# A change to a kernel

A Trainium2 kernel in Tile. Each change is traced through the code before it is run; then its result is given, and at the end why.

## The kernel

This version passes the check below.

~~~python
from contextlib import ExitStack
import concourse.bass as bass
import concourse.tile as tile
from concourse import mybir
from concourse._compat import with_exitstack
from concourse.bass import ts
from concourse.masks import make_identity
F32 = mybir.dt.float32
BF16 = mybir.dt.bfloat16
AF = mybir.ActivationFunctionType
ALU = mybir.AluOpType
AX = mybir.AxisListType
P = 128
GROUP = 512
BPG = GROUP // P
BAND = 8
QBLK = 16
AHEAD = 2
EPS = 1e-5
SIXTH = 1.0 / 6.0
@with_exitstack
def preln_xpos_retention_fp4_ffn_kernel(
    ctx: ExitStack,
    tc: tile.TileContext,
    x: bass.AP,
    w_q: bass.AP,
    w_k: bass.AP,
    w_v: bass.AP,
    w_gate: bass.AP,
    w_up: bass.AP,
    w_down: bass.AP,
    rope: bass.AP,
    decay: bass.AP,
    out: bass.AP,
):
    nc = tc.nc
    B, L, H = x.shape
    F = w_gate.shape[0]
    HC = H // P
    NB = L // P
    NG = L // GROUP
    FH = F // 2
    FC = -(-F // P)
    WR = 88
    WC = F // WR
    cpool = ctx.enter_context(tc.tile_pool(name="consts", bufs=1))
    act_p = ctx.enter_context(tc.tile_pool(name="acts", bufs=4))
    prob_p = ctx.enter_context(tc.tile_pool(name="probs", bufs=2))
    ffn_p = ctx.enter_context(tc.tile_pool(name="ffn", bufs=2))
    small = ctx.enter_context(tc.tile_pool(name="small", bufs=4))
    ps_s = ctx.enter_context(tc.tile_pool(name="ps_s", bufs=2, space=bass.MemoryType.PSUM))
    ps_t = ctx.enter_context(tc.tile_pool(name="ps_t", bufs=2, space=bass.MemoryType.PSUM))
    ps_m = ctx.enter_context(tc.tile_pool(name="ps_m", bufs=2, space=bass.MemoryType.PSUM))
    x_tiles = {}
    def load_x(b, g):
        if b >= B:
            return
        t = act_p.tile([P, BPG, H], F32, tag="x", bufs=5, name=f"x_{b}_{g}")
        nc.sync.dma_start(
            t, x[b, g * GROUP : (g + 1) * GROUP, :].rearrange("(c p) d -> p c d", p=P)
        )
        x_tiles[b, g] = t
    load_x(0, 0)
    ident = cpool.tile([P, P], F32, name="ident")
    make_identity(nc, ident)
    neg_half = cpool.tile([P, BPG], F32, name="neg_half")
    nc.gpsimd.memset(neg_half, -0.5)
    w_pair = {}
    for name, src in (("q", w_q), ("k", w_k)):
        raw = prob_p.tile([P, L], F32, tag="p", name=f"w{name}_raw")[:, : HC * H]
        raw = raw.rearrange("p (c d) -> p c d", c=HC)
        nc.sync.dma_start(raw, src.rearrange("(c p) d -> p c d", p=P))
        t = cpool.tile([P, HC, 2, H // 2], F32, name=f"w{name}_pair")
        for half in range(2):
            nc.vector.tensor_copy(t[:, :, half, :], raw[:, :, half::2])
        w_pair[name] = t
    wv_sb = cpool.tile([P, HC, H], F32, name="wv_sb")
    nc.sync.dma_start(wv_sb, w_v.rearrange("(c p) d -> p c d", p=P))
    rope_sb = cpool.tile([P, 4, L], F32, name="rope_sb")
    for g in range(NG):
        nc.sync.dma_start(
            rope_sb[:, :, ts(g, GROUP)],
            rope[:, :, g * GROUP : (g + 1) * GROUP].rearrange("t p l -> p t l"),
        )
        if g + 1 < NG:
            load_x(0, g + 1)
    decay_sb = cpool.tile([P, 2 * BAND + 1, P], F32, name="decay_sb")
    nc.sync.dma_start(decay_sb, decay)
    wg_t = cpool.tile([P, HC, F], F32, name="wg_t")
    wu_t = cpool.tile([P, HC, F], F32, name="wu_t")
    wd_t = cpool.tile([P, FC, H], F32, name="wd_t")
    def layernorm_scale(mv, n, name):
        r = small.tile([P, BPG], F32, tag="rstd", name=f"rstd_{name}")
        nc.vector.tensor_scalar(r[:, :n], mv[:, :n, 1], EPS, None, ALU.add)
        nc.gpsimd.tensor_tensor(r[:, :n], r[:, :n], neg_half[:, :n], ALU.pow)
        return r
    def fp4_normalize(t, rows, n, name):
        nb = n // QBLK
        v = t[:rows, :n]
        v3 = v.rearrange("p (k e) -> p k e", e=QBLK)
        amax = small.tile([P, F // QBLK], F32, tag="amax", bufs=2, name=f"amax_{name}")[:rows, :nb]
        y = small.tile([P, F // QBLK], F32, tag="sixth", bufs=2, name=f"sixth_{name}")[:rows, :nb]
        res = small.tile([P, F // QBLK], F32, tag="res", bufs=2, name=f"res_{name}")[:rows, :nb]
        scale = small.tile([P, F // QBLK], F32, tag="scale", name=f"scale_{name}")[:rows, :nb]
        inv = small.tile([P, F // QBLK], F32, tag="inv", bufs=2, name=f"inv_{name}")[:rows, :nb]
        nc.vector.tensor_reduce(amax, v3, AX.X, ALU.max, apply_absolute_value=True)
        nc.vector.tensor_scalar(y, amax, SIXTH, None, ALU.mult)
        nc.vector.scalar_tensor_tensor(res, y, -4.0, amax, ALU.mult, ALU.add)
        nc.vector.scalar_tensor_tensor(res, y, -2.0, res, ALU.mult, ALU.add)
        nc.vector.scalar_tensor_tensor(scale, res, SIXTH, y, ALU.mult, ALU.add)
        nc.vector.tensor_scalar(scale, scale, 1e-12, None, ALU.max)
        nc.vector.reciprocal(inv, scale)
        nc.gpsimd.tensor_tensor(
            v3, v3, inv.unsqueeze(2).broadcast_to([rows, nb, QBLK]), ALU.mult
        )
        mag = ffn_p.tile([P, F], F32, tag="mag", name=f"mag_{name}")[:rows, :n]
        sgn = ffn_p.tile([P, F], BF16, tag="sgn", name=f"sgn_{name}")[:rows, :n]
        nc.scalar.activation(mag, v, AF.Abs)
        nc.scalar.activation(sgn, v, AF.Sign)
        return v3, mag, sgn, scale, name
    def fp4_round(v3, mag, sgn, scale, name):
        rows, nb, _ = v3.shape
        n = nb * QBLK
        lo = ffn_p.tile([P, F], BF16, tag="lo", bufs=1, name=f"lo_{name}")[:rows, :n]
        hi = ffn_p.tile([P, F], BF16, tag="hi", name=f"hi_{name}")[:rows, :n]
        nc.vector.tensor_scalar(hi, mag, 5.0, 2.0, ALU.is_gt, ALU.mult)
        for mid in (3.5, 2.5):
            nc.vector.scalar_tensor_tensor(hi, mag, mid, hi, ALU.is_gt, ALU.add)
        nc.vector.tensor_scalar(lo, mag, 1.75, None, ALU.is_gt)
        for mid in (1.25, 0.75, 0.25):
            nc.vector.scalar_tensor_tensor(lo, mag, mid, lo, ALU.is_gt, ALU.add)
        nc.vector.scalar_tensor_tensor(hi, lo, 0.5, hi, ALU.mult, ALU.add)
        nc.gpsimd.tensor_tensor(hi, hi, sgn, ALU.mult)
        nc.gpsimd.tensor_tensor(
            v3,
            hi.rearrange("p (k e) -> p k e", e=QBLK),
            scale.unsqueeze(2).broadcast_to([rows, nb, QBLK]),
            ALU.mult,
        )
    def ffn_weights():
        for name, src, dst in (("g", w_gate, wg_t), ("u", w_up, wu_t)):
            raw = prob_p.tile([P, L], F32, tag="p", name=f"w{name}_rows")
            nc.sync.dma_start(
                raw[:WR, : WC * H].rearrange("p (c k) -> p c k", c=WC),
                src.rearrange("(c p) k -> p c k", p=WR),
            )
            for c2 in range(WC // 2):
                fp4_round(*fp4_normalize(raw[:, c2 * 2 * H : (c2 + 1) * 2 * H], WR, 2 * H, f"w{name}{c2}"))
                pt = ps_t.tile([P, 512], F32, tag="t", name=f"pt_w{name}{c2}")
                for kc in range(HC):
                    for j in range(2):
                        nc.tensor.transpose(
                            pt[:, (kc * 2 + j) * WR : (kc * 2 + j + 1) * WR],
                            raw[:WR, (c2 * 2 + j) * H + kc * P : (c2 * 2 + j) * H + (kc + 1) * P],
                            ident[:WR, :WR],
                        )
                nc.scalar.copy(
                    dst[:, :, c2 * 2 * WR : (c2 + 1) * 2 * WR],
                    pt[:, : HC * 2 * WR].rearrange("p (k r) -> p k r", k=HC),
                )
        raw = prob_p.tile([P, L], F32, tag="p", name="wd_rows")
        nc.sync.dma_start(
            raw[:, : HC * F].rearrange("p (c k) -> p c k", c=HC),
            w_down.rearrange("(c p) k -> p c k", p=P),
        )
        for c in range(HC):
            fp4_round(*fp4_normalize(raw[:, c * F : (c + 1) * F], P, F, f"wd{c}"))
        for fc in range(FC):
            w = min(P, F - fc * P)
            pt = ps_t.tile([P, 512], F32, tag="t", name=f"pt_wd{fc}")
            for c in range(HC):
                nc.tensor.transpose(
                    pt[:w, ts(c, P)], raw[:, c * F + fc * P : c * F + fc * P + w], ident
                )
            nc.scalar.copy(wd_t[:w, fc, :], pt[:w, :H])
    qt, kt, vt = {}, {}, {}
    def project(b, g):
        xt = x_tiles[b, g]
        mv = small.tile([P, BPG, 2], F32, tag="mv4", bufs=2, name=f"mv_{b}_{g}")
        for c in range(BPG):
            st = small.tile([P, 6], F32, tag="st", name=f"st_{b}_{g}_{c}")
            nc.vector.bn_stats(st, xt[:, c, :])
            nc.vector.bn_aggr(mv[:, c, :], st)
        rstd = layernorm_scale(mv, BPG, f"a{b}_{g}")
        xn_t = act_p.tile([P, HC, GROUP], F32, tag="xn_t", bufs=2, name=f"xnt_{b}_{g}")
        for c2 in range(BPG // 2):
            pt = ps_t.tile([P, HC, 2, P], F32, tag="t", name=f"pt_x_{b}_{g}_{c2}")
            for j in range(2):
                c = c2 * 2 + j
                xn = ffn_p.tile([P, H], F32, tag="xn", bufs=1, name=f"xn_{b}_{g}_{c}")
                nc.vector.tensor_scalar(
                    xn, xt[:, c, :], mv[:, c, 0:1], rstd[:, c : c + 1], ALU.subtract, ALU.mult
                )
                for hc in range(HC):
                    nc.tensor.transpose(pt[:, hc, j, :], xn[:, ts(hc, P)], ident)
            nc.scalar.copy(
                xn_t[:, :, c2 * 2 * P : (c2 + 1) * 2 * P], pt.rearrange("p h j t -> p h (j t)")
            )
        for name, dst, row in (("q", qt, 0), ("k", kt, 2)):
            cos = rope_sb[:, row, ts(g, GROUP)]
            sin = rope_sb[:, row + 1, ts(g, GROUP)]
            pp = ps_s.tile([P, 2, GROUP], F32, tag="s", name=f"pp_{name}_{b}_{g}")
            for half in range(2):
                for hc in range(HC):
                    nc.tensor.matmul(
                        pp[:, half, :],
                        w_pair[name][:, hc, half, :],
                        xn_t[:, hc, :],
                        start=(hc == 0),
                        stop=(hc == HC - 1),
                    )
            t = act_p.tile([P, 2, GROUP], F32, tag=f"{name}t", name=f"{name}t_{b}_{g}")
            for half, (op, other) in enumerate(((ALU.subtract, 1), (ALU.add, 0))):
                rot = act_p.tile([P, GROUP], F32, tag="rot", bufs=2, name=f"rot_{name}{half}_{b}_{g}")
                nc.vector.tensor_tensor(t[:, half, :], pp[:, half, :], cos, ALU.mult)
                nc.vector.tensor_tensor(rot, pp[:, other, :], sin, ALU.mult)
                nc.gpsimd.tensor_tensor(t[:, half, :], t[:, half, :], rot, op)
            dst[b, g] = t
        v = act_p.tile([P, BPG, H], F32, tag="vt", name=f"v_{b}_{g}")
        for c2 in range(BPG // 2):
            pv = ps_m.tile([P, 2, H], F32, tag="m", name=f"pv_{b}_{g}_{c2}")
            for j in range(2):
                for hc in range(HC):
                    nc.tensor.matmul(
                        pv[:, j, :],
                        xn_t[:, hc, ts(c2 * 2 + j, P)],
                        wv_sb[:, hc, :],
                        start=(hc == 0),
                        stop=(hc == HC - 1),
                    )
            nc.scalar.copy(v[:, c2 * 2 : (c2 + 1) * 2, :], pv)
        vt[b, g] = v
    raw_scores, prob = {}, {}
    def scores(n):
        b, i = divmod(n, NB)
        q = qt[b, i // BPG]
        pss = []
        m2 = small.tile([P, 2], F32, tag="m2", name=f"m2_{n}")
        for half in range(2):
            ps = ps_s.tile([P, 2, GROUP], F32, tag="s", name=f"s_{n}_{half}")
            for dc in range(2):
                for j in range(2):
                    nc.tensor.matmul(
                        ps[:, j, :],
                        q[:, dc, ts(i % BPG, P)],
                        kt[b, half * 2 + j][:, dc, :],
                        start=(dc == 0),
                        stop=(dc == 1),
                    )
            nc.vector.tensor_reduce(m2[:, half : half + 1], ps, AX.XY, ALU.max)
            pss.append(ps)
        nmax = small.tile([P, 1], F32, tag="nmax", name=f"nmax_{n}")
        nc.vector.tensor_reduce(nmax, m2, AX.X, ALU.max, negate=True)
        raw_scores[n] = (pss, nmax)
    def exponentials(n):
        pss, nmax = raw_scores.pop(n)
        pr = prob_p.tile([P, L], F32, tag="p", name=f"p_{n}")
        sums = small.tile([P, 2], F32, tag="sums", name=f"sums_{n}")
        for half in range(2):
            nc.scalar.activation(
                pr[:, half * 2 * GROUP : (half + 1) * 2 * GROUP],
                pss[half].rearrange("p j k -> p (j k)"),
                AF.Exp,
                bias=nmax,
                accum_out=sums[:, half : half + 1],
            )
        prob[n] = (pr, sums)
    mid = {}
    turned = {}
    def chunks_of(n):
        i = n % NB
        lo, hi = max(0, i - BAND), min(NB - 1, i + BAND)
        return [range(j, min(j + BPG, hi + 1)) for j in range(lo, hi + 1, BPG)]
    def turn_p(n, c):
        chunks, pr = chunks_of(n), prob[n][0]
        if c >= len(chunks):
            return
        pt = ps_t.tile([P, BPG, P], F32, tag="t", name=f"pt_p_{n}_{c}")
        for j, k in enumerate(chunks[c]):
            nc.tensor.transpose(pt[:, j, :], pr[:, ts(k, P)], ident)
        p_t = prob_p.tile([P, BPG, P], F32, tag="p_t", bufs=4, name=f"p_t_{n}_{c}")
        d0, w = chunks[c][0] - n % NB + BAND, len(chunks[c])
        nc.vector.tensor_tensor(
            p_t[:, :w, :], pt[:, :w, :], decay_sb[:, d0 : d0 + w, :], ALU.mult
        )
        turned[n, c] = p_t
    def attend(n):
        b, i = divmod(n, NB)
        chunks = chunks_of(n)
        po = ps_m.tile([P, H], F32, tag="m", name=f"o_{n}")
        for c, keys in enumerate(chunks):
            turn_p(n, c + AHEAD)
            p_t = turned.pop((n, c))
            for j, k in enumerate(keys):
                nc.tensor.matmul(
                    po,
                    p_t[:, j, :],
                    vt[b, k // BPG][:, k % BPG, :],
                    start=(k == chunks[0][0]),
                    stop=(k == chunks[-1][-1]),
                )
        _, sums = prob.pop(n)
        rs = small.tile([P, 1], F32, tag="rs", name=f"rs_{n}")
        nc.vector.tensor_tensor(rs, sums[:, 0:1], sums[:, 1:2], ALU.add)
        nc.vector.reciprocal(rs, rs)
        x1 = ffn_p.tile([P, H], F32, tag="x1", bufs=4, name=f"x1_{n}")
        nc.vector.scalar_tensor_tensor(
            x1, po, rs, x_tiles[b, i // BPG][:, i % BPG, :], ALU.mult, ALU.add
        )
        st = small.tile([P, 6], F32, tag="st", name=f"st2_{n}")
        mv = small.tile([P, 1, 2], F32, tag="mv1", bufs=2, name=f"mv2_{n}")
        nc.vector.bn_stats(st, x1)
        nc.vector.bn_aggr(mv[:, 0, :], st)
        rstd = layernorm_scale(mv, 1, f"f{n}")
        xq = ffn_p.tile([P, H], F32, tag="xq", name=f"xq_{n}")
        nc.vector.tensor_scalar(xq, x1, mv[:, 0, 0:1], rstd[:, 0:1], ALU.subtract, ALU.mult)
        mid[n] = (x1, xq)
        return fp4_normalize(xq, P, H, f"x{n}")
    hid = {}
    def turn_xq(n):
        x1, xq = mid.pop(n)
        pt = ps_t.tile([P, HC, P], F32, tag="t", name=f"pt_xq_{n}")
        for hc in range(HC):
            nc.tensor.transpose(pt[:, hc, :], xq[:, ts(hc, P)], ident)
        xq_t = ffn_p.tile([P, HC, P], F32, tag="xq_t", bufs=1, name=f"xq_t_{n}")
        nc.scalar.copy(xq_t, pt)
        mid[n] = (x1, xq_t)
    def gate_up(n):
        x1, xq_t = mid.pop(n)
        pss = []
        for what, w in (("gate", wg_t), ("up", wu_t)):
            ps = ps_s.tile([P, 2, GROUP], F32, tag="s", name=f"{what}_{n}")
            for hc in range(HC):
                for half in range(2):
                    nc.tensor.matmul(
                        ps[:, half, :FH],
                        xq_t[:, hc, :],
                        w[:, hc, ts(half, FH)],
                        start=(hc == 0),
                        stop=(hc == HC - 1),
                    )
            pss.append(ps[:, :, :FH])
        sl = ffn_p.tile([P, 2, FH], F32, tag="silu", bufs=1, name=f"silu_{n}")
        nc.scalar.activation(sl, pss[0], AF.Silu)
        h = ffn_p.tile([P, F], F32, tag="h", name=f"h_{n}")
        nc.vector.tensor_tensor(h.rearrange("p (j f) -> p j f", j=2), pss[1], sl, ALU.mult)
        hid[n] = (x1, h)
        return fp4_normalize(h, P, F, f"h{n}")
    def turn_h(n):
        x1, h = hid.pop(n)
        h_t = ffn_p.tile([P, FC, P], F32, tag="h_t", bufs=1, name=f"h_t_{n}")
        for f0 in range(0, FC, 4):
            nf = min(4, FC - f0)
            pt = ps_t.tile([P, 4, P], F32, tag="t", name=f"pt_h_{n}_{f0}")
            full = 0
            for j in range(nf):
                w = min(P, F - (f0 + j) * P)
                full += w == P
                nc.tensor.transpose(
                    pt[:w, j, :], h[:, (f0 + j) * P : (f0 + j) * P + w], ident
                )
            nc.scalar.copy(h_t[:, f0 : f0 + full, :], pt[:, :full, :])
            if full < nf:
                w = F - (FC - 1) * P
                nc.scalar.copy(h_t[:w, FC - 1, :], pt[:w, nf - 1, :])
        hid[n] = (x1, h_t)
    def down(n):
        b, i = divmod(n, NB)
        x1, h_t = hid.pop(n)
        pd = ps_m.tile([P, H], F32, tag="m", name=f"d_{n}")
        for fc in range(FC):
            w = min(P, F - fc * P)
            nc.tensor.matmul(
                pd, h_t[:w, fc, :], wd_t[:w, fc, :], start=(fc == 0), stop=(fc == FC - 1)
            )
        o = ffn_p.tile([P, H], F32, tag="o", name=f"out_{n}")
        nc.vector.tensor_tensor(o, pd, x1, ALU.add)
        nc.sync.dma_start(out[b, ts(i, P), :], o)
    total = B * NB
    def feed_forward(n, more, halves):
        if 0 <= n - 3 < total:
            turn_h(n - 3)
        if 0 <= n - 2 < total:
            halves.append(gate_up(n - 2))
        more(1)
        for half in halves:
            fp4_round(*half)
        more(2)
        if 0 <= n - 3 < total:
            down(n - 3)
        more(3)
    for n in range(total + 3):
        b, i = divmod(n, NB)
        if n < total and i == 0:
            if n:
                for c in range(AHEAD):
                    turn_p(n - 1, c)
                turn_xq(n - 2)
            halves = [attend(n - 1)] if n else []
            project(b, 0)
            feed_forward(n, lambda g: project(b, g), halves)
            load_x(b + 1, 0)
            scores(n)
            exponentials(n)
            if n == 0:
                ffn_weights()
            continue
        if n - 1 < total:
            for c in range(AHEAD):
                turn_p(n - 1, c)
        if n < total:
            scores(n)
        if 0 <= n - 2 < total:
            turn_xq(n - 2)
        if n < total:
            exponentials(n)
        halves = []
        if n - 1 < total:
            halves.append(attend(n - 1))
            bp, ip = divmod(n - 1, NB)
            if ip % BPG == BPG - 1 and ip // BPG + 1 < NG:
                load_x(bp + 1, ip // BPG + 1)
        feed_forward(n, lambda g: None, halves)
def _rope_tables(np, L, D):
    f4 = np.float32
    half = D // 2
    at = np.arange(L, dtype=f4)
    base = ((np.arange(0, D, 2, dtype=f4) + f4(0.4 * D)) / f4(1.4 * D)).astype(np.float64)
    power = (at / f4(512.0)).astype(np.float64)
    scale = (base[:, None] ** power[None, :]).astype(f4)
    expo = (np.arange(half, dtype=f4) / f4(half)).astype(np.float64)
    inv_freq = f4(1.0) / (10000.0**expo).astype(f4)
    angle = (inv_freq[:, None] * at[None, :]).astype(np.float64)
    cos, sin = np.cos(angle).astype(f4), np.sin(angle).astype(f4)
    inverse = f4(1.0) / scale
    return np.ascontiguousarray(np.stack([cos * scale, sin * scale, cos * inverse, sin * inverse]))
def _decay_blocks(np):
    at = np.arange(P)
    away = np.arange(-BAND, BAND + 1) * P
    d = np.abs(away[None, :, None] + at[:, None, None] - at[None, None, :])
    return (np.float64(np.float32(0.9)) ** d).astype(np.float32)
_INS = [
    "L0_attn_X", "L0_attn_W_Q", "L0_attn_W_K", "L0_attn_W_V",
    "L0_ffn_w_gate", "L0_ffn_w_up", "L0_ffn_w_down",
]
def kernel(**inputs):
    import numpy as _np
    import concourse.bacc as _bacc
    from concourse.bass_utils import run_bass_kernel_spmd as _run
    nc = _bacc.Bacc("TRN2", target_bir_lowering=False, num_devices=1)
    given = {name: _np.ascontiguousarray(inputs[name]) for name in _INS}
    shape = given["L0_attn_X"].shape
    given["rope"] = _rope_tables(_np, shape[1], shape[2])
    given["decay"] = _decay_blocks(_np)
    arrays, args = {}, []
    for name, a in given.items():
        arrays[f"in_{name}_dram"] = a
        args.append(
            nc.dram_tensor(f"in_{name}_dram", a.shape, mybir.dt.from_np(a.dtype), kind="ExternalInput").ap()
        )
    args.append(nc.dram_tensor("out_0_dram", shape, F32, kind="ExternalOutput").ap())
    with tile.TileContext(nc) as tc:
        preln_xpos_retention_fp4_ffn_kernel(tc, *args)
    r = _run(nc, [arrays], core_ids=[0])
    return r.results[0]["out_0_dram"]
~~~

## The check

Each version is built for the chip and then run in the instruction-level simulator with its race detector on. The run must end, and the outputs must be finite and agree with the reference within bounds. A version can fail by a data race, a semaphore race, a deadlock, NaN or inf, wrong values, a read of memory that it has not written, or a refusal by the build. The simulator fills memory that was never written with NaN and refuses most reads of bytes that still belong to an earlier tile. Tile gives a tile its slot at its first write; tiles of one tag take their slots in the order in which the code first writes them, while other ready work may be reordered; a deadlock over slots is found when the kernel is built.

## Change 1, to the kernel above

~~~diff
--- before.py
+++ after.py
@@ -51,16 +51,23 @@
     ps_s = ctx.enter_context(tc.tile_pool(name="ps_s", bufs=2, space=bass.MemoryType.PSUM))
     ps_t = ctx.enter_context(tc.tile_pool(name="ps_t", bufs=2, space=bass.MemoryType.PSUM))
     ps_m = ctx.enter_context(tc.tile_pool(name="ps_m", bufs=2, space=bass.MemoryType.PSUM))
-    x_tiles = {}
-    def load_x(b, g):
-        if b >= B:
+    groups, residual = {}, {}
+    def load_group(k):
+        if k >= B * NG:
             return
-        t = act_p.tile([P, BPG, H], F32, tag="x", bufs=5, name=f"x_{b}_{g}")
-        nc.sync.dma_start(
-            t, x[b, g * GROUP : (g + 1) * GROUP, :].rearrange("(c p) d -> p c d", p=P)
-        )
-        x_tiles[b, g] = t
-    load_x(0, 0)
+        b, g = divmod(k, NG)
+        at = slice(g * GROUP, (g + 1) * GROUP)
+        xt = act_p.tile([P, BPG, H], F32, tag="x", bufs=2, name=f"x_{k}")
+        nc.sync.dma_start(xt, x[b, at, :].rearrange("(c p) d -> p c d", p=P))
+        tables = act_p.tile([P, 4, GROUP], F32, tag="rope", bufs=2, name=f"rope_{k}")
+        nc.sync.dma_start(tables, rope[:, :, at].rearrange("t p l -> p t l"))
+        groups[k] = (xt, tables)
+    def load_residual(n):
+        b, i = divmod(n, NB)
+        t = act_p.tile([P, H], F32, tag="xr", bufs=3, name=f"xr_{n}")
+        nc.sync.dma_start(t, x[b, ts(i, P), :])
+        residual[n] = t
+    load_group(0)
     ident = cpool.tile([P, P], F32, name="ident")
     make_identity(nc, ident)
     neg_half = cpool.tile([P, BPG], F32, name="neg_half")
@@ -76,14 +83,7 @@
         w_pair[name] = t
     wv_sb = cpool.tile([P, HC, H], F32, name="wv_sb")
     nc.sync.dma_start(wv_sb, w_v.rearrange("(c p) d -> p c d", p=P))
-    rope_sb = cpool.tile([P, 4, L], F32, name="rope_sb")
-    for g in range(NG):
-        nc.sync.dma_start(
-            rope_sb[:, :, ts(g, GROUP)],
-            rope[:, :, g * GROUP : (g + 1) * GROUP].rearrange("t p l -> p t l"),
-        )
-        if g + 1 < NG:
-            load_x(0, g + 1)
+    load_group(1)
     decay_sb = cpool.tile([P, 2 * BAND + 1, P], F32, name="decay_sb")
     nc.sync.dma_start(decay_sb, decay)
     wg_t = cpool.tile([P, HC, F], F32, name="wg_t")
@@ -174,20 +174,21 @@
                 )
             nc.scalar.copy(wd_t[:w, fc, :], pt[:w, :H])
     qt, kt, vt = {}, {}, {}
-    def project(b, g):
-        xt = x_tiles[b, g]
-        mv = small.tile([P, BPG, 2], F32, tag="mv4", bufs=2, name=f"mv_{b}_{g}")
+    normed = {}
+    def normalize(k):
+        xt = groups[k][0]
+        mv = small.tile([P, BPG, 2], F32, tag="mv4", bufs=2, name=f"mv_{k}")
         for c in range(BPG):
-            st = small.tile([P, 6], F32, tag="st", name=f"st_{b}_{g}_{c}")
+            st = small.tile([P, 6], F32, tag="st", name=f"st_{k}_{c}")
             nc.vector.bn_stats(st, xt[:, c, :])
             nc.vector.bn_aggr(mv[:, c, :], st)
-        rstd = layernorm_scale(mv, BPG, f"a{b}_{g}")
-        xn_t = act_p.tile([P, HC, GROUP], F32, tag="xn_t", bufs=2, name=f"xnt_{b}_{g}")
+        rstd = layernorm_scale(mv, BPG, f"a{k}")
+        xn_t = act_p.tile([P, HC, GROUP], F32, tag="xn_t", bufs=1, name=f"xnt_{k}")
         for c2 in range(BPG // 2):
-            pt = ps_t.tile([P, HC, 2, P], F32, tag="t", name=f"pt_x_{b}_{g}_{c2}")
+            pt = ps_t.tile([P, HC, 2, P], F32, tag="t", name=f"pt_x_{k}_{c2}")
             for j in range(2):
                 c = c2 * 2 + j
-                xn = ffn_p.tile([P, H], F32, tag="xn", bufs=1, name=f"xn_{b}_{g}_{c}")
+                xn = ffn_p.tile([P, H], F32, tag="xn", bufs=2, name=f"xn_{k}_{c}")
                 nc.vector.tensor_scalar(
                     xn, xt[:, c, :], mv[:, c, 0:1], rstd[:, c : c + 1], ALU.subtract, ALU.mult
                 )
@@ -196,29 +197,32 @@
             nc.scalar.copy(
                 xn_t[:, :, c2 * 2 * P : (c2 + 1) * 2 * P], pt.rearrange("p h j t -> p h (j t)")
             )
-        for name, dst, row in (("q", qt, 0), ("k", kt, 2)):
-            cos = rope_sb[:, row, ts(g, GROUP)]
-            sin = rope_sb[:, row + 1, ts(g, GROUP)]
-            pp = ps_s.tile([P, 2, GROUP], F32, tag="s", name=f"pp_{name}_{b}_{g}")
-            for half in range(2):
-                for hc in range(HC):
-                    nc.tensor.matmul(
-                        pp[:, half, :],
-                        w_pair[name][:, hc, half, :],
-                        xn_t[:, hc, :],
-                        start=(hc == 0),
-                        stop=(hc == HC - 1),
-                    )
-            t = act_p.tile([P, 2, GROUP], F32, tag=f"{name}t", name=f"{name}t_{b}_{g}")
-            for half, (op, other) in enumerate(((ALU.subtract, 1), (ALU.add, 0))):
-                rot = act_p.tile([P, GROUP], F32, tag="rot", bufs=2, name=f"rot_{name}{half}_{b}_{g}")
-                nc.vector.tensor_tensor(t[:, half, :], pp[:, half, :], cos, ALU.mult)
-                nc.vector.tensor_tensor(rot, pp[:, other, :], sin, ALU.mult)
-                nc.gpsimd.tensor_tensor(t[:, half, :], t[:, half, :], rot, op)
-            dst[b, g] = t
-        v = act_p.tile([P, BPG, H], F32, tag="vt", name=f"v_{b}_{g}")
+        normed[k] = xn_t
+    def project_rotated(k, name, dst, row, bufs):
+        tables, xn_t = groups[k][1], normed[k]
+        cos, sin = tables[:, row, :], tables[:, row + 1, :]
+        pp = ps_s.tile([P, 2, GROUP], F32, tag="s", name=f"pp_{name}_{k}")
+        for half in range(2):
+            for hc in range(HC):
+                nc.tensor.matmul(
+                    pp[:, half, :],
+                    w_pair[name][:, hc, half, :],
+                    xn_t[:, hc, :],
+                    start=(hc == 0),
+                    stop=(hc == HC - 1),
+                )
+        t = act_p.tile([P, 2, GROUP], F32, tag=f"{name}t", bufs=bufs, name=f"{name}t_{k}")
+        for half, (op, other) in enumerate(((ALU.subtract, 1), (ALU.add, 0))):
+            rot = act_p.tile([P, GROUP], F32, tag="rot", bufs=2, name=f"rot_{name}{half}_{k}")
+            nc.vector.tensor_tensor(t[:, half, :], pp[:, half, :], cos, ALU.mult)
+            nc.vector.tensor_tensor(rot, pp[:, other, :], sin, ALU.mult)
+            nc.gpsimd.tensor_tensor(t[:, half, :], t[:, half, :], rot, op)
+        dst[divmod(k, NG)] = t
+    def project_v(k):
+        xn_t = normed[k]
+        v = act_p.tile([P, BPG, H], F32, tag="vt", bufs=6, name=f"v_{k}")
         for c2 in range(BPG // 2):
-            pv = ps_m.tile([P, 2, H], F32, tag="m", name=f"pv_{b}_{g}_{c2}")
+            pv = ps_m.tile([P, 2, H], F32, tag="m", name=f"pv_{k}_{c2}")
             for j in range(2):
                 for hc in range(HC):
                     nc.tensor.matmul(
@@ -229,7 +233,13 @@
                         stop=(hc == HC - 1),
                     )
             nc.scalar.copy(v[:, c2 * 2 : (c2 + 1) * 2, :], pv)
-        vt[b, g] = v
+        vt[divmod(k, NG)] = v
+    PARTS = (
+        normalize,
+        lambda k: project_rotated(k, "k", kt, 2, 2 * NG),
+        lambda k: project_rotated(k, "q", qt, 0, NG + 1),
+        project_v,
+    )
     raw_scores, prob = {}, {}
     def scores(n):
         b, i = divmod(n, NB)
@@ -305,7 +315,7 @@
         nc.vector.reciprocal(rs, rs)
         x1 = ffn_p.tile([P, H], F32, tag="x1", bufs=4, name=f"x1_{n}")
         nc.vector.scalar_tensor_tensor(
-            x1, po, rs, x_tiles[b, i // BPG][:, i % BPG, :], ALU.mult, ALU.add
+            x1, po, rs, residual.pop(n), ALU.mult, ALU.add
         )
         st = small.tile([P, 6], F32, tag="st", name=f"st2_{n}")
         mv = small.tile([P, 1, 2], F32, tag="mv1", bufs=2, name=f"mv2_{n}")
@@ -377,50 +387,40 @@
         nc.vector.tensor_tensor(o, pd, x1, ALU.add)
         nc.sync.dma_start(out[b, ts(i, P), :], o)
     total = B * NB
-    def feed_forward(n, more, halves):
-        if 0 <= n - 3 < total:
-            turn_h(n - 3)
-        if 0 <= n - 2 < total:
-            halves.append(gate_up(n - 2))
-        more(1)
-        for half in halves:
-            fp4_round(*half)
-        more(2)
-        if 0 <= n - 3 < total:
-            down(n - 3)
-        more(3)
+    for g in range(NG):
+        for part in PARTS:
+            part(g)
+        load_group(g + 2)
     for n in range(total + 3):
         b, i = divmod(n, NB)
-        if n < total and i == 0:
-            if n:
-                for c in range(AHEAD):
-                    turn_p(n - 1, c)
-                turn_xq(n - 2)
-            halves = [attend(n - 1)] if n else []
-            project(b, 0)
-            feed_forward(n, lambda g: project(b, g), halves)
-            load_x(b + 1, 0)
-            scores(n)
-            exponentials(n)
-            if n == 0:
-                ffn_weights()
-            continue
-        if n - 1 < total:
+        if n - 1 < total and n:
             for c in range(AHEAD):
                 turn_p(n - 1, c)
         if n < total:
+            load_residual(n)
             scores(n)
         if 0 <= n - 2 < total:
             turn_xq(n - 2)
         if n < total:
             exponentials(n)
+        if n == 0:
+            ffn_weights()
         halves = []
-        if n - 1 < total:
+        if 0 <= n - 1 < total:
             halves.append(attend(n - 1))
-            bp, ip = divmod(n - 1, NB)
-            if ip % BPG == BPG - 1 and ip // BPG + 1 < NG:
-                load_x(bp + 1, ip // BPG + 1)
-        feed_forward(n, lambda g: None, halves)
+        k = NG + n // BPG
+        if k < B * NG:
+            PARTS[n % BPG](k)
+            if n % BPG == BPG - 1:
+                load_group(k + 2)
+        if 0 <= n - 3 < total:
+            turn_h(n - 3)
+        if 0 <= n - 2 < total:
+            halves.append(gate_up(n - 2))
+        for half in halves:
+            fp4_round(*half)
+        if 0 <= n - 3 < total:
+            down(n - 3)
 def _rope_tables(np, L, D):
     f4 = np.float32
     half = D // 2
~~~

### Trace

1. The diff, hunk by hunk.
 - Loading: `load_x` (tag "x", 5 slots) becomes `load_group(k)`: tag "x" with 2 slots, and a new tag "rope" with 2 slots. `load_residual(n)` adds tag "xr" with 3 slots.
 - Constants: `rope_sb` [P, 4, L] goes and `load_group(1)` stands in its place.
 - `project` splits into `normalize` (tag "xn_t" 2 to 1, "xn" 1 to 2), `project_rotated` ("kt" 4 to 2*NG, "qt" 4 to NG+1, "s" in PSUM) and `project_v` ("vt" 4 to 6, "m" in PSUM).
 - `attend`: the residual operand becomes `residual.pop(n)`.
 - Main loop: batch 0 is projected up front; later groups are projected one part per block, with `k = NG + n // BPG` and `PARTS[n % BPG](k)`.

2. Shapes. `pp[:, half, :]` fills P partitions from H // 2 columns, so H = 256 and HC = 2. `scores` uses groups `half * 2 + j`, 0 to 3, so NG = 4, L = 2048, NB = 16. B is not printed. The code has `b + 1` loads, and the new projection pipeline is only alive when B is at least 2; B >= 2 is taken below.

3. Does SBUF still fit? Changes per partition, in KiB: rope_sb -32, rope tiles 2 x 8 = +16, x from 5 x 4 to 2 x 4 = -12, xr +3, kt +16, qt +4, vt +8, xn_t -4, xn +1. The sum is 0, so the space is what the earlier version had. PSUM pools are untouched.

4. Are `groups[k]` entries written before use? Before the first loop, groups 0 and 1 are loaded. After the parts of g = 0, 1, 2, 3 the loop loads 2, 3, 4, 5. At n = 3 group 6 is loaded, at n = 7 group 7. `normalize(4)` at n = 0 finds group 4; `normalize(6)` at n = 8 finds group 6. "x" of group 4 is last read at n = 0 and its "rope" tile at n = 2, so the load of group 6 at n = 3 finds both earlier uses already traced. This closes.

5. Is the single "xn_t" slot enough? `normalize(5)` at n = 4 writes it; the last reader of group 4's tile is `project_v(4)` at n = 3, earlier in the code. The upfront loop also finishes `project_v(g)` before `normalize(g + 1)`. By itself this order is sound, provided each `project_v` can finish.

6. "kt", 8 slots. Groups 0 to 7 fill them. Group 8, if any, is written at n = 17; group 0's keys are last read by `scores(15)` at n = 15. Closed by `2 * NG`.

7. "qt", 5 slots. Groups 0 to 4 fill them, group 4 at n = 2. Group 5 at n = 6 takes group 0's slot; its last reader is `scores(3)` at n = 3. Group 6 at n = 10 takes group 1's, last read at n = 7. Closed.

8. "xr": `load_residual(n)` is read in `attend(n)` at trip n + 1, so two are alive and three slots suffice. `residual.pop(n)` is a [P, H] F32 tile in SBUF, the same shape as the replaced slice, read by VectorE beside `po` in PSUM. That stays within the one-tensor-from-PSUM limit that the Trainium skill states for VectorE.

9. "vt", 6 slots. Groups 0 to 3 are written upfront, group 4 at n = 3, group 5 at n = 7: all six are occupied. Group 6 comes at n = 11, since k = 4 + 11 // 4 = 6 and 11 % 4 = 3 selects `project_v`. It needs a slot from an earlier group. Is group 0 dead by then?
 `attend(m)` runs in trip m + 1 and reads blocks from `max(0, i - BAND)`. For m = 11 that is block 3, which is `vt[0, 0][:, 3, :]`. So the last reader of v_0 is `attend(11)`, in trip n = 12. At n = 11 only `attend(10)` has been written. Groups 1 to 5 live longer still: v_1 is needed through `attend(15)`. No slot is free when `nc.scalar.copy(v[:, c2 * 2 : ...], pv)` of v_6 is reached.

10. Could reordering rescue it by letting `attend(11)` run ahead of that copy? Its accumulator is `po = ps_m.tile(..., tag="m")`, from two slots. First writes of tag "m" in code order around here are: o_10, pv_6_0, pv_6_1, d_8 (from `down(n - 3)` at n = 11), then o_11 at n = 12. A tag's tiles are first written in that order. pv_6_0 and pv_6_1 are written by matmuls that do not touch v_6, so they can take both slots once o_10 and earlier tiles go. Each is released only by its copy into v_6. The first copy waits for v_0's slot. d_8 then has no slot, and o_11 stands behind d_8.
 If instead pv_6_1 were held back, d_8 and o_11 would still be behind it in the tag's order. Either way o_11 cannot start.

11. The cycle: copy into v_6 waits for v_0's release; that release waits for the matmuls of `attend(11)` on `vt[0, 0]`; those wait for an "m" slot after pv_6_0 and pv_6_1; these slots wait for the copies into v_6. The cycle depends on slot order only, so no engine timing breaks it.

12. Remaining places. "p": at n = 0 p_0 holds one slot while wg, wu and wd pass through the other, and p_1 follows wd; no loop there. "s": pp tiles of a part are drained by VectorE products before gate and up follow; nothing in them waits on a later tile. PSUM accumulations keep `start` on the first `hc` for each output. `attend` at n = 0 is guarded by `0 <= n - 1`. No unwritten read appears.

13. Weighing: the loads, keys, queries and space close. The value pool is one trip short: 6 slots serve seven groups needed together between n = 11 and n = 12. With more than one batch this is certain on every schedule and is expected to be found as a slot deadlock when the kernel is built. Only B = 1, which would leave the new pipeline idle, would avoid it.

Verdict before the run: it deadlocks (chance of passing: 4 in 100).

### Result

The version deadlocked.

~~~text
DeadlockException: Deadlock detected!
Tile x_9_3549 (needed by I-3550, InstDMACopy from kernel.py::61) is waiting for a slot of tag 'x' of pool 'acts' (bufs=2); all of that tag's slots are held by x_7_2004, x_8_2796.
Tile rope_9_3551 (needed by I-3552, InstDMACopy from kernel.py::63) is waiting for a slot of tag 'rope' of pool 'acts' (bufs=2); all of that tag's slots are held by rope_7_2006, rope_8_2798.
Tile xr_14_3283 (needed by I-3284, InstDMACopy from kernel.py::68) is waiting for a slot of tag 'xr' of pool 'acts' (bufs=3); all of that tag's slots are held by xr_11_2699, xr_12_2891, xr_13_3101.
Tile v_6_2783 (needed by I-2789, InstTensorCopy from kernel.py::235) is waiting for a slot of tag 'vt' of pool 'acts' (bufs=6); all of that tag's slots are held by v_0_176, v_1_258, v_2_340, v_3_422, v_4_1216, v_5_1991.
Tile d_8_2867 (needed by I-2868, InstMatmult from kernel.py::383) is waiting for a slot of tag 'm' of pool 'ps_m' (bufs=2); all of that tag's slots are held by pv_6_0_2784, pv_6_1_2790.
If the tiles on a line above must be live at the same time, raise bufs= for their tag or give some of them another tag.
  line 462, in kernel: with tile.TileContext(nc) as tc:
~~~

## Trying a fix

Steps 9 to 11 found it: `v_6` waits on tag 'vt', held by `v_0` to `v_5`; `pv_6_0` and `pv_6_1` hold tag 'm', where `d_8` waits. The repair must place `project_v(6)` after `attend(11)`; one trip's delay does so without a seventh slot.

~~~diff
--- before.py
+++ after.py
@@ -409,8 +409,8 @@
         if 0 <= n - 1 < total:
             halves.append(attend(n - 1))
-        k = NG + n // BPG
-        if k < B * NG:
-            PARTS[n % BPG](k)
-            if n % BPG == BPG - 1:
+        k = NG + (n - 1) // BPG
+        if n and k < B * NG:
+            PARTS[(n - 1) % BPG](k)
+            if n % BPG == 0:
                 load_group(k + 2)
         if 0 <= n - 3 < total:
~~~

`v_6` moves to trip 12, after `attend(11)`; `v_7` to trip 16, after `attend(15)`; `v_10` to trip 28, after `attend(27)`. Six slots then suffice, and no space is added. Group 7 still has its keys at trip 14 and queries at 15, before `scores(16)`; its values precede their first reader, `attend(16 + 4)`. The x and rope loads keep their relation to the parts. The `n` guard prevents a repeat of group 3. A slot cycle overlooked elsewhere remains the risk. Chance of passing: 90 in 100.

The patched version passed the check.

The pass confirms that `project_v`, one trip later, fits six "vt" slots with the same buffers. The patch cures the fault: the reader of v_0 now stands before the write of v_6. It gives up parts in trip 0 and moves `project_v(7)` from trip 15 to 16; rolling projection stays. The delay is not the only order that the slots allow, as "must" before the run had it: `bufs=7` for "vt" would let `v_6` be written where it stood, its space untested. The patched version was not run on a chip.

## Why change 1 failed

The deciding rule is the slot order stated with the check: a reused slot must be released by readers that can finish without anything behind the waiting write. Before the change, `project(b, 0)` of a new batch was written after `attend(n - 1)`, the last reader of the old batch. Four "vt" slots sufficed, because no value group of the next batch was written while the old ones had readers still to come.

On a chip. The build stops while the instructions are being ordered, so no program exists and nothing reaches a chip.

The trace in hindsight. The forecast was right, by the real cause. Steps 9 to 11 decided it, and the message shows the first branch of step 10.

The recount of the space in step 3 gives 0 KiB again. The trips in steps 4 to 8 hold for the failing version; the patched version moves the parts one trip later and passes.

Step 2 left B open and took it as at least 2. The name x_9 means B * NG exceeds 9, so with NG = 4 B is at least 3, which settles that doubt. The run of the patched version showed no second fault behind the first.

To carry over. When whole-batch buffers become a rolling pool with parts interleaved into a loop, find for each reused slot the trip of its last reader and see whether this reader is written before the new tile's first write. If it is written after, it may still run first as reordered work, but not if it, or work it needs, depends on the blocked write, stands behind it in some tag's order, or needs a slot of some tag, such as a shared PSUM tag, that comes free only after that write.
